# A change to a kernel

A Trainium2 kernel in raw Bass. Each change is traced through the code before it is run; then its result is given, and at the end why.

## The kernel

This version passes the check below. Lines that stand in the diff are not repeated here, as marked.

~~~python
from contextlib import ExitStack
import numpy as np
import concourse.bass as bass
# ... lines 4 to 10 stand in the diff
P = 128
NS, C, L = 128, 64, 1024
# ... lines 13 to 31 stand in the diff
AGG = -(-(C + 1) // AO)
AGG_OUT = [min(AO, C - AO * a) for a in range(AGG)]
MLP_PARTS = {"condt": NS, "w0": D, "w1": D, "w2": KE, "b0": 1, "b1": 1, "fside": 1,
             "smask": 2,
             "parity": 2,
             "pairs": NP,
# ... lines 38 to 44 stand in the diff
            return ctx.enter_context(nc.sbuf_tensor(name, shape, dt))
        def ps(name, shape):
# ... lines 47 to 61 stand in the diff
        wlo = sb("wlo", [P, 2, G, P], F32R)
        wsum = wraw[:, 0:2 * G].rearrange("p (b g) c -> p b g c", b=2)
        residual = wraw[:, 2 * G:]
        mixw = sb("mixw", [AO * EX, AGG, P])
        mlps = sb("mlps", [P, MLP_COLS])
        cut = dict(zip(MLP_PARTS, np.cumsum([0, *MLP_PARTS.values()])))
# ... lines 68 to 74 stand in the diff
        expv = sb("expv", [P, KE])
        att = sb("att", [P, AO, EX])
# ... lines 77 to 96 stand in the diff
        ycol_made = sem("ycol_made")
        ynat_made = sem("ynat_made")
        mixv_made = sem("mixv_made")
        gam_mm = sem("gam_mm")
# ... lines 101 to 107 stand in the diff
        act_mlp = sem("act_mlp")
        soft = sem("soft")
        beta_mm = sem("beta_mm")
# ... lines 111 to 224 stand in the diff
            act.wait_ge(mm, 1)
# ... lines 226 to 315 stand in the diff
            dve.wait_ge(mm, 3)
            nc.vector.tensor_reduce(negmax[:], sps[:, 2 * NS:2 * NS + KE], AX.X, ALU.max, negate=True).then_inc(soft, 1)
            dve.wait_ge(w_hi, 1)
            nc.vector.tensor_tensor(wlo[:], wsum, whi[:].bitcast(F32), ALU.subtract).then_inc(w_lo, 1)
            dve.wait_ge(act_mlp, 3)
            nc.vector.reciprocal(erec[:], esum[:]).then_inc(soft, 1)
            nc.vector.tensor_copy(att[:, :, 2 * KE], parity[:, 0:1].broadcast_to([P, AO])).then_inc(soft, 1)
            dve.wait_ge(soft, 2)
# ... lines 324 to 356 stand in the diff
                if a >= 2:
                    pe.wait_ge(agg_out, a - 1)
                n = min(AO, C + 1 - AO * a)
# ... lines 360 to 405 stand in the diff
            nc.tensor.matmul(sps[:, NS:2 * NS], w1s, h1[:], start=True, stop=True).then_inc(mm, 1)
            pe.wait_ge(act_mlp, 2)
            nc.tensor.matmul(sps[:, 2 * NS:2 * NS + KE], h2[:], w2s, start=True, stop=False)
            nc.tensor.matmul(sps[:, 2 * NS:2 * NS + KE], ones[0:1], b2s[0:1], start=False, stop=True).then_inc(mm, 1)
            pe.wait_ge(cw_in, 16)
            for k in range(2):
                last = nc.tensor.matmul(gps[:, NP:2 * NP], cws[:, k], condt[:, k::2], start=k == 0, stop=k == 1)
            last.then_inc(beta_mm, 1)
            pe.wait_ge(w_hi, 1)
            conv(0, 0, 0)
            pe.wait_ge(soft, 5)
            nc.tensor.matmul(sps[0:AO * EX, 3 * NS:3 * NS + NP], att[:].rearrange("p o e -> p (o e)"), pairs,
                             start=True, stop=True).then_inc(mm, 1)
            for g in range(1, G):
                conv(0, 0, g)
            pe.wait_ge(soft, 6)
            pe.wait_ge(mix_in, 16)
            for a in range(AGG):
                if a in (3, 5, 7):
# ... lines 425 to 481 stand in the diff
    mix_w[:, :C + 1] = np.concatenate([experts, identity])
    mix_w = mix_w.reshape(EX, AGG, AO, P).transpose(2, 0, 1, 3).reshape(AO * EX, AGG, P)
    mlp = np.zeros((P, MLP_COLS), np.float32)
# ... lines 485 to 498 stand in the diff
    args = [nc.dram_tensor(n, v.shape, mybir.dt.from_np(v.dtype), kind="ExternalInput").ap() for n, v in arrays.items()]
    args.append(nc.dram_tensor("out", (NS, C, L), F32, kind="ExternalOutput").ap())
    build(nc, *args)
    r = run_bass_kernel_spmd(nc, [arrays], core_ids=[0])
    return r.results[0]["out"]
~~~

## The check

Each version is built for the chip and then run in the instruction-level simulator with its race detector on. The run must end, and the outputs must be finite and agree with the reference within bounds. A version can fail by a data race, a semaphore race, a deadlock, NaN or inf, wrong values, a read of memory that it has not written, or a refusal by the build. The simulator fills memory that was never written with NaN and refuses most reads of bytes that still belong to an earlier tile. The race detector takes semaphore waits and drains, with what follows from them, as order. Queue order serves between TensorE's matmuls and transposes, except in the row-tile case below; on another engine it does not order a compute instruction's write after an earlier compute instruction's read, whatever the distance. It also counts as data races, when nothing orders them, two engines on one PSUM bank and 32-partition quadrant, reads included; two matmuls from different row tiles of one tiling mode into one bank and quadrant; and two Pool instructions in which different Q7 cores both read or both write the same 16 partitions, the cores being counted from each operand's start partition. A wait on an engine's compute instruction covers its earlier compute instructions. Most reads of SBUF or PSUM bytes last written under another tensor's name are refused, padding included.

## Change 1, to the kernel above

~~~diff
--- before.py
+++ after.py
@@ -4,7 +4,6 @@
 from concourse import mybir
 F32 = mybir.dt.float32
 F32R = mybir.dt.float32r
-I32 = mybir.dt.int32
 ALU = mybir.AluOpType
 ACT = mybir.ActivationFunctionType
 AX = mybir.AxisListType
@@ -13,19 +12,18 @@
 G, TAPS, PAD = 4, 9, 4
 CG = C // G
 KQ = 4
+CC = CG // KQ
 PH = 8
-NJ = L // PH
-JB = NJ // 32
-CC = CG // KQ
-SG = 2 * G
-S = 4
-NB = NS // S
+S = 8
+NU = NS // S
+NB = 2 * NU
 PR = S // 2
 NP = NS // 2
+H = L // 2
+NJ = H // PH
 KE = 8
 D = 128
-XW = PAD + L
-TJ = NJ + 1
+XW = L + 2 * PAD
 BANK = 512
 EX = 2 * KE + 1
 AO = P // EX
@@ -38,7 +36,7 @@
              "turn": AO,
              "ones": P, "b2": KE}
 MLP_COLS = sum(MLP_PARTS.values())
-def build(nc, x, conv_w, mlp, cond_w, mix_w, edge_bits, out):
+def build(nc, x, conv_w, mlp, cond_w, mix_w, out):
     ctx = ExitStack()
     with ctx:
         def sb(name, shape, dt=F32):
@@ -47,15 +45,14 @@
             return ctx.enter_context(nc.psum_tensor(name, shape, F32))
         def sem(name):
             return ctx.enter_context(nc.semaphore(name))
-        xin = [sb(f"xin{i}", [P, PR, XW]) for i in range(2)]
-        xcol = sb("xcol", [P, JB, PH, CC, PR, SG])
-        xph = [sb(f"xph{i}", [P, S, G, TJ]) for i in range(2)]
-        xhi = [sb(f"xhi{i}", [P, S, G, TJ], F32R) for i in range(2)]
-        xlo = [sb(f"xlo{i}", [P, S, G, TJ], F32R) for i in range(2)]
-        ycol = sb("ycol", [P, PR * JB, PH * CC, 2, G])
-        ynat = [sb(f"ynat{i}", [P, PR, L]) for i in range(2)]
+        xin = [sb(f"xin{i}", [P, CC, XW]) for i in range(2)]
+        xph = [sb(f"xph{i}", [P, NJ + 1, S * G]) for i in range(2)]
+        xhi = [sb(f"xhi{i}", [P, NJ + 1, S * G], F32R) for i in range(2)]
+        xlo = [sb(f"xlo{i}", [P, NJ + 1, S * G], F32R) for i in range(2)]
+        ycol = sb("ycol", [P, 2, NJ // 16, PH // 2, 2, 2, G, CC])
+        ynat = [sb(f"ynat{i}", [P, PH // 2, 2, NJ, 2, 2]) for i in range(2)]
         zout = [sb(f"zout{i}", [P, PR, L]) for i in range(2)]
-        mixt = sb("mixt", [P, CG, G, NP])
+        mixt = sb("mixt", [P, C, NP])
         mixv = [sb(f"mixv{i}", [P, PR, P]) for i in range(2)]
         wraw = sb("wraw", [P, 2 * G + 2, P])
         whi = sb("whi", [P, 2, G, P], F32R)
@@ -68,7 +65,6 @@
         condt, w0s, w1s, w2s, b0s, b1s, fsides, smask, parity, pairs, turn, ones, b2s = (
             mlps[:, cut[n]:cut[n] + MLP_PARTS[n]] for n in MLP_PARTS)
         cws = sb("cws", [P, 2, P])
-        ebits = sb("ebits", [P, 2], I32)
         warm = sb("warm", [P, 1])
         h1, h2 = sb("h1", [P, NS]), sb("h2", [P, NS])
         negmax, esum, erec = sb("negmax", [P, 1]), sb("esum", [P, 1]), sb("erec", [P, 1])
@@ -77,20 +73,16 @@
         attt = sb("attt", [AO * EX, AO, NP])
         beta = sb("beta", [P, 2, NP])
         gam = [sb(f"gam{i}", [P, PR]) for i in range(2)]
-        yps = [ps(f"yps{g}", [P, 2, PR * NJ]) for g in range(G)]
-        zps = ps("zps", [P, L])
+        yps = [ps(f"yps{g}", [P, BANK]) for g in range(G)]
+        zps = ps("zps", [P, 2 * BANK])
         gps = ps("gps", [P, BANK])
         sps = ps("sps", [P, BANK])
         x_in = [sem(f"x_in{i}") for i in range(2)]
         x_first = sem("x_first")
         z_out = [sem(f"z_out{i}") for i in range(2)]
-        mlp_in, cw_in, w_in, e_in, mix_in = (sem(n) for n in (
-            "mlp_in", "cw_in", "w_in", "e_in", "mix_in"))
-        wrapped_0 = sem("wrapped_0")
-        wrapped = sem("wrapped")
-        cols_made = sem("cols_made")
+        mlp_in, cw_in, w_in, mix_in = (sem(n) for n in ("mlp_in", "cw_in", "w_in", "mix_in"))
+        zeroed = sem("zeroed")
         turned = sem("turned")
-        edged = sem("edged")
         hi_made = sem("hi_made")
         lo_made = sem("lo_made")
         conv_done = sem("conv_done")
@@ -101,7 +93,6 @@
         gam_made = sem("gam_made")
         mix_done = sem("mix_done")
         z_made = sem("z_made")
-        zeroed = sem("zeroed")
         w_sum = sem("w_sum")
         w_hi, w_lo = sem("w_hi"), sem("w_lo")
         mm = sem("mm")
@@ -111,114 +102,119 @@
         beta_made = sem("beta_made")
         agg_mm = sem("agg_mm")
         agg_out = sem("agg_out")
-        def x_rows(t, pair):
-            return t.rearrange("(n s) (g c) l -> n c (s g) l", s=2, g=G)[bass.ds(pair, 1)].rearrange(
-                "n c q l -> (n c) q l")
-        def yflat(g):
-            return yps[g][:].rearrange("p s j -> p (s j)")
+        def x_block(u, k, t):
+            return x.rearrange("(u t s) (g k c) l -> u t k (s g) c l", t=2, s=S // 2, k=KQ, c=CC)[
+                bass.ds(u, 1), t, k].rearrange("u q c l -> (u q) c l")
+        def x_places(slot, k, t):
+            return xin[slot][32 * k + t:32 * k + 32:2]
+        def z_rows(u, o):
+            return out.rearrange("(b s) c l -> b (s c) l", s=2)[bass.ds(PR * u + o, 1)].rearrange("b p l -> (b p) l")
+        def columns(v, g, b):
+            return v.rearrange("p j (s g t) -> p g j s t", g=G, t=2)[:, g, b:b + NJ]
         block = ctx.enter_context(nc.Block())
         @block.sync
         def _(sp):
-            def load(n, slot):
-                if not (isinstance(n, int) and n < 2):
-                    sp.wait_ge(cols_made, 2 * n - 2)
-                for r in range(PR):
-                    sp.dma_start(xin[slot][:, r, PAD:], x_rows(x, 2 * n + r)).then_inc(x_in[slot], 16)
-            def store(n, slot, pairs=range(PR)):
-                for r in pairs:
-                    sp.wait_ge(z_made, 2 * n + r + 1)
-                    sp.dma_start(x_rows(out, 2 * n + r), zout[slot][:, r]).then_inc(z_out[slot], 16)
-            for r in range(PR):
-                sp.dma_start(xin[0][:, r, PAD:], x_rows(x, r)).then_inc((x_first, x_in[0])[r], 16)
+            def load(u, slot):
+                if not (isinstance(u, int) and u < 2):
+                    sp.wait_ge(turned, 2 * u - 2)
+                for k in range(KQ):
+                    for t in range(2):
+                        sp.dma_start(x_places(slot, k, t)[:, :, PAD:PAD + L], x_block(u, k, t)).then_inc(x_in[slot], 16)
+            def store(u, slot):
+                for o in range(PR):
+                    sp.wait_ge(z_made, 8 * u + 5 + o)
+                    sp.dma_start(z_rows(u, o), zout[slot][:, o]).then_inc(z_out[slot], 16)
+            for k in range(2):
+                for t in range(2):
+                    sp.dma_start(x_places(0, k, t)[:, :, PAD:PAD + H + PAD],
+                                 x_block(0, k, t)[:, :, 0:H + PAD]).then_inc(x_first, 16)
             sp.dma_start(mlps[:], mlp).then_inc(mlp_in, 16)
-            sp.dma_start(wraw[:], conv_w).then_inc(w_in, 16)
-            load(1, 1)
+            for k in range(KQ):
+                for t in range(2):
+                    sp.dma_start(x_places(0, k, t)[:, :, PAD + H + PAD:PAD + L],
+                                 x_block(0, k, t)[:, :, H + PAD:]).then_inc(x_in[0], 16)
             sp.dma_start(cws[:], cond_w).then_inc(cw_in, 16)
             sp.dma_start(mixw[:], mix_w).then_inc(mix_in, 16)
-            for n in range(2, 6):
-                load(n, n % 2)
+            load(1, 1)
+            load(2, 0)
+            load(3, 1)
             store(0, 0)
-            with sp.Fori(1, NB // 2 - 2) as i:
+            with sp.Fori(1, NU // 2 - 1) as i:
                 for c in range(2):
-                    load(2 * i + c + 4, c)
+                    load(2 * i + c + 2, c)
                     store(2 * i + c - 1, 1 - c)
-            for n in range(NB - 5, NB - 1):
-                store(n, n % 2)
-            store(NB - 1, 1, [0])
+            store(NU - 3, 1)
+            store(NU - 2, 0)
             for h in range(2):
-                sp.wait_ge(z_made, 2 * NB + h)
-                sp.dma_start(x_rows(out, NP - 1)[:, :, BANK * h:BANK * h + BANK],
-                             zout[1][:, 1, BANK * h:BANK * h + BANK]).then_inc(z_out[1], 16)
-            for slot in range(2):
-                sp.wait_ge(z_out[slot], 32 * (NB // 2) + 16 * slot)
+                for o in range(PR):
+                    sp.wait_ge(z_made, 8 * (NU - 1) + PR * h + o + 1)
+                    sp.dma_start(z_rows(NU - 1, o)[:, H * h:H * h + H],
+                                 zout[1][:, o, H * h:H * h + H]).then_inc(z_out[1], 16)
+            sp.wait_ge(z_out[0], 64 * (NU // 2))
+            sp.wait_ge(z_out[1], 64 * (NU // 2) + 64)
         @block.gpsimd
         def _(pool):
             def low(n, slot):
-                for h in range(2):
-                    pool.wait_ge(hi_made, 2 * n + h + 1)
-                    g = slice(2 * h, 2 * h + 2)
-                    nc.gpsimd.tensor_tensor(xlo[slot][:, :, g], xph[slot][:, :, g], xhi[slot][:, :, g].bitcast(F32),
-                                            ALU.subtract).then_inc(lo_made, 1)
-            def matrices(n, slot):
-                if not (isinstance(n, int) and n < 2):
-                    pool.wait_ge(mix_done, 2 * n - 2)
-                for r in range(PR):
+                pool.wait_ge(hi_made, n + 1)
+                nc.gpsimd.tensor_tensor(xlo[slot][:], xph[slot][:], xhi[slot][:].bitcast(F32),
+                                        ALU.subtract).then_inc(lo_made, 1)
+            def matrices(u, slot):
+                if not (isinstance(u, int) and u < 2):
+                    pool.wait_ge(mix_done, 8 * u - 8)
+                for o in range(PR):
                     nc.gpsimd.tensor_tensor(
-                        mixv[slot][:, r].rearrange("p (c s g) -> p c s g", c=CG, s=2),
-                        mixt[:, :, :, bass.ds(2 * n + r, 1)].rearrange("p c g o -> p c o g").broadcast_to([P, CG, 2, G]),
-                        smask.unsqueeze(1).unsqueeze(3).broadcast_to([P, CG, 2, G]),
+                        mixv[slot][:, o].rearrange("p (s c) -> p s c", s=2),
+                        mixt[:, :, bass.ds(PR * u + o, 1)].rearrange("p c b -> p b c").broadcast_to([P, 2, C]),
+                        smask.unsqueeze(2).broadcast_to([P, 2, C]),
                         ALU.mult).then_inc(mixv_made, 1)
             nc.gpsimd.memset(warm[:], 0.0).then_inc(zeroed, 1)
-            for r in range(PR):
-                pool.wait_ge((x_first, x_in[0])[r], 16)
-                nc.gpsimd.tensor_copy(xin[0][:, r, 0:PAD], xin[0][:, r, L:]).then_inc(wrapped_0, 1)
+            for i in range(2):
+                for at in (0, PAD + L):
+                    nc.gpsimd.memset(xin[i][:, :, at:at + PAD], 0.0).then_inc(zeroed, 1)
             low(0, 0)
             low(1, 1)
             pool.wait_ge(agg_out, AGG)
             matrices(0, 0)
             low(2, 0)
             matrices(1, 1)
-            with pool.Fori(1, NB // 2 - 1) as i:
+            low(3, 1)
+            with pool.Fori(1, NU // 2) as i:
                 for c in range(2):
-                    low(2 * i + c + 1, 1 - c)
+                    low(4 * i + 2 * c, 0)
                     matrices(2 * i + c, c)
-            low(NB - 1, 1)
-            matrices(NB - 2, 0)
-            matrices(NB - 1, 1)
+                    low(4 * i + 2 * c + 1, 1)
         @block.scalar
         def _(act):
-            def wrap(n, slot):
-                act.wait_ge(x_in[slot], 16 * n + 16)
-                nc.scalar.activation(xin[slot][:, :, 0:PAD], xin[slot][:, :, L:], ACT.Copy).then_inc(wrapped, 1)
-            def high(n, slot, halves=range(2)):
-                act.wait_ge(edged, n + 1)
-                for h in halves:
-                    if not (isinstance(n, int) and n < 2):
-                        act.wait_ge(conv_done, 4 * n - 6 + 2 * h)
-                    g = slice(2 * h, 2 * h + 2)
-                    nc.scalar.activation(xhi[slot][:, :, g], xph[slot][:, :, g], ACT.Copy).then_inc(hi_made, 1)
-            def bias(n, slot, r):
-                act.wait_ge(gam_mm, 2 * n + r + 1)
-                nc.scalar.activation(gam[slot][:, r:r + 1], gps[:, 2 * slot + r:2 * slot + r + 1], ACT.Identity,
-                                     bias=beta[:, 1, bass.ds(2 * n + r, 1)]).then_inc(gam_made, 1)
-                act.wait_ge(gam_made, 2 * n + r + 1)
-            def place(slot, r, at, product):
-                size = product.shape[1]
-                return nc.scalar.activation(
-                    zout[slot][:, r, at:at + size].rearrange("p (b j q) -> p b q j", j=32, q=PH),
-                    product.rearrange("p (b q j) -> p b q j", j=32, q=PH), ACT.Identity, bias=gam[slot][:, r:r + 1])
-            def evacuate(n, slot, pairs=range(PR)):
-                for r in pairs:
-                    bias(n, slot, r)
-                    act.wait_ge(mix_done, 2 * n + r + 1)
-                    if r == 0 and not (isinstance(n, int) and n < 2):
-                        act.wait_ge(z_out[slot], 32 * (n // 2) if isinstance(n, int) else 16 * n - 16 * slot)
-                    place(slot, r, 0, zps[:]).then_inc(z_made, 1)
+            def high(n, slot):
+                act.wait_ge(turned, n + 1)
+                if not (isinstance(n, int) and n < 2):
+                    act.wait_ge(conv_done, 4 * n - 4)
+                nc.scalar.activation(xhi[slot][:], xph[slot][:], ACT.Copy).then_inc(hi_made, 1)
+            def bias(u, slot, o):
+                act.wait_ge(gam_mm, 4 * u + o + 1)
+                nc.scalar.activation(gam[slot][:, o:o + 1], gps[:, PR * slot + o:PR * slot + o + 1], ACT.Identity,
+                                     bias=beta[:, 1, bass.ds(PR * u + o, 1)]).then_inc(gam_made, 1)
+                act.wait_ge(gam_made, 4 * u + o + 1)
+            def evacuate(u, slot, h):
+                for o in range(PR):
+                    if h == 0:
+                        bias(u, slot, o)
+                    act.wait_ge(mix_done, 8 * u + PR * h + o + 1)
+                    if h == 0 and o == 0 and not (isinstance(u, int) and u < 2):
+                        act.wait_ge(z_out[slot], 32 * u - 32 * slot)
+                    nc.scalar.activation(
+                        zout[slot][:, o, H * h:H * h + H].rearrange("p (j u v) -> p u j v", u=4, v=2),
+                        zps[:, BANK * (o % 2):BANK * (o % 2) + BANK].rearrange("p (u j v) -> p u j v", u=4, v=2),
+                        ACT.Identity, bias=gam[slot][:, o:o + 1]).then_inc(z_made, 1)
             def gather(a):
                 act.wait_ge(agg_mm, a + 1)
-                nc.scalar.activation(mixt[:].rearrange("p c g b -> p (c g b)")[:, AO * NP * a:AO * NP * a + NP * AGG_OUT[a]],
+                nc.scalar.activation(mixt[:].rearrange("p c b -> p (c b)")[:, AO * NP * a:AO * NP * a + NP * AGG_OUT[a]],
                                      zps[:, BANK * (a % 2):BANK * (a % 2) + NP * AGG_OUT[a]], ACT.Copy).then_inc(agg_out, 1)
-            act.dma_start(ebits[:], edge_bits).then_inc(e_in, 16)
+            for k in range(2, KQ):
+                for t in range(2):
+                    act.dma_start(x_places(0, k, t)[:, :, PAD:PAD + H + PAD],
+                                  x_block(0, k, t)[:, :, 0:H + PAD]).then_inc(x_first, 16)
+            act.dma_start(wraw[:], conv_w).then_inc(w_in, 16)
             act.wait_ge(zeroed, 1)
             nc.scalar.activation(warm[:], warm[:], ACT.Gelu)
             act.wait_ge(mlp_in, 16)
@@ -226,90 +222,62 @@
             nc.scalar.activation(h1[:], sps[:, 0:NS], ACT.Gelu, bias=b0s).then_inc(act_mlp, 1)
             act.wait_ge(mm, 2)
             nc.scalar.activation(h2[:], sps[:, NS:2 * NS], ACT.Gelu, bias=b1s).then_inc(act_mlp, 1)
-            high(0, 0, [0])
+            high(0, 0)
             act.wait_ge(w_sum, 1)
             nc.scalar.activation(whi[:], wsum, ACT.Copy).then_inc(w_hi, 1)
             act.wait_ge(soft, 1)
             nc.scalar.activation(expv[:], sps[:, 2 * NS:2 * NS + KE], ACT.Exp, bias=negmax[:],
                                  accum_out=esum[:]).then_inc(act_mlp, 1)
-            wrap(1, 1)
-            high(0, 0, [1])
-            wrap(2, 0)
-            high(1, 1)
             act.wait_ge(beta_mm, 1)
             nc.scalar.activation(beta[:, 0], gps[:, NP:2 * NP], ACT.Identity, bias=fsides).then_inc(beta_made, 1)
-            wrap(3, 1)
+            high(1, 1)
             for a in range(AGG):
                 gather(a)
             last = BANK * ((AGG - 1) % 2) + NP * AGG_OUT[-1]
             nc.scalar.activation(beta[:, 1], zps[:, last:last + NP], ACT.Copy).then_inc(beta_made, 1)
             high(2, 0)
             act.wait_ge(beta_made, 2)
-            def around(n, slot):
-                wrap(n + 4, slot)
-                evacuate(n, slot)
-                high(n + 3, 1 - slot)
-            for n in range(2):
-                around(n, n)
-            with act.Fori(1, NB // 2 - 2) as i:
+            evacuate(0, 0, 0)
+            high(3, 1)
+            evacuate(0, 0, 1)
+            with act.Fori(1, NU - 1, 2) as i:
                 for c in range(2):
-                    around(2 * i + c, c)
-            evacuate(NB - 4, 0)
-            high(NB - 1, 1)
-            evacuate(NB - 3, 1)
-            evacuate(NB - 2, 0, [0])
-            bias(NB - 2, 0, 1)
-            act.wait_ge(mix_done, 2 * NB - 2)
-            place(0, 1, 0, yflat(0))
-            place(0, 1, BANK, yflat(1)).then_inc(z_made, 1)
-            evacuate(NB - 1, 1, [0])
-            bias(NB - 1, 1, 1)
-            for h in range(2):
-                act.wait_ge(mix_done, 2 * NB + h)
-                place(1, 1, BANK * h, yflat(2 + h)).then_inc(z_made, 1)
+                    high(2 * i + 2 * c + 2, 0)
+                    evacuate(i + c, 1 - c, 0)
+                    high(2 * i + 2 * c + 3, 1)
+                    evacuate(i + c, 1 - c, 1)
+            evacuate(NU - 1, 1, 0)
+            evacuate(NU - 1, 1, 1)
         @block.vector
         def _(dve):
-            def columns(n, slot, r):
-                if isinstance(n, int) and n < 1:
-                    dve.wait_ge(wrapped_0, r + 1)
-                elif r == 0:
-                    dve.wait_ge(wrapped, n)
-                    dve.wait_ge(turned, n)
+            def phases(n, slot, h, u_slot):
+                if isinstance(n, int) and n == 0:
+                    dve.wait_ge(zeroed, 5)
+                    dve.wait_ge(x_first, 128)
+                elif h == 0:
+                    dve.wait_ge(x_in[u_slot], 32 * n + 128 - 64 * u_slot)
+                elif isinstance(n, int) and n == 1:
+                    dve.wait_ge(x_in[0], 128)
+                if not (isinstance(n, int) and n < 2):
+                    dve.wait_ge(lo_made, n - 1)
                 nc.vector.transpose(
-                    xcol[:, :, :, :, r].rearrange("q b p c h -> q (b p) c h"),
-                    xin[slot][:, r, 0:L].rearrange("q (b j p) -> q b p j", j=32, p=PH)).then_inc(cols_made, 1)
-            def phases(n, slot):
-                dve.wait_ge(cols_made, 2 * n + 2)
-                if not (isinstance(n, int) and n < 2):
-                    dve.wait_ge(lo_made, 2 * n - 2)
-                nc.vector.transpose(
-                    xph[slot][:, :, :, 0:NJ].rearrange("q s g (b j) -> q b (s g) j", j=32),
-                    xcol[:].rearrange("q b p c r h -> q b (r h) (p c)")).then_inc(turned, 1)
-            def edges(n, slot):
-                v = xph[slot][:].bitcast(I32).rearrange("q s g j -> q j (s g)")
-                dve.wait_ge(turned, n + 1)
-                nc.vector.tensor_tensor(v[:, NJ::-NJ], v[:, 0:1].broadcast_to([P, 2, S * G]),
-                                        ebits[:].unsqueeze(2).broadcast_to([P, 2, S * G]),
-                                        ALU.bitwise_and).then_inc(edged, 1)
+                    xph[slot][:],
+                    xin[u_slot][:, :, H * h:H * h + H + PH].rearrange("q c (j p) -> q j c p", p=PH)).then_inc(turned, 1)
             def y_columns(n, g):
                 dve.wait_ge(conv_done, 4 * n + g + 1)
                 if g == 0 and not (isinstance(n, int) and n < 1):
                     dve.wait_ge(ynat_made, n)
-                nc.vector.transpose(ycol[:, :, :, :, g].rearrange("q b c s -> q s b c"),
-                                    yps[g][:].rearrange("q s (b j) -> q s b j", j=32)).then_inc(ycol_made, 1)
+                nc.vector.transpose(
+                    ycol[:, :, :, :, :, :, g].rearrange("p m j u v s c -> p m s (j u v) c"),
+                    yps[g][:].rearrange("p (j s t) -> p s j t", s=S // 2, t=2)).then_inc(ycol_made, 1)
             def y_natural(n, slot):
                 dve.wait_ge(ycol_made, 4 * n + 4)
                 if not (isinstance(n, int) and n < 2):
-                    dve.wait_ge(mix_done, 2 * n - 2)
-                nc.vector.transpose(ynat[slot].rearrange("q r c -> q (r c)"),
-                                    ycol[:].rearrange("q b c s g -> q (b c s g)")).then_inc(ynat_made, 1)
-            def ahead(n, slot):
-                for r in range(PR):
-                    columns(n, slot, r)
-                phases(n, slot)
-                edges(n, slot)
-            dve.wait_ge(e_in, 16)
-            ahead(0, 0)
+                    dve.wait_ge(mix_done, 4 * n - 4)
+                nc.vector.transpose(
+                    ynat[slot][:].rearrange("p u m (j i) v t -> p (u m j) v i t", i=16),
+                    ycol[:].rearrange("p m j u v s g c -> p u (m j) (v s g c)")).then_inc(ynat_made, 1)
+            phases(0, 0, 0, 0)
             dve.wait_ge(w_in, 16)
             nc.vector.tensor_tensor(wsum, wsum, residual.unsqueeze(2).broadcast_to([P, 2, G, P]),
                                     ALU.add).then_inc(w_sum, 1)
@@ -324,33 +292,26 @@
             for k in range(2):
                 nc.vector.tensor_scalar(att[:, :, KE * k:KE * k + KE], expv[:].unsqueeze(1).broadcast_to([P, AO, KE]),
                                         erec[:], parity[:, k:k + 1], ALU.mult, ALU.mult).then_inc(soft, 1)
-            for r in range(PR):
-                columns(1, 1, r)
+            phases(1, 1, 1, 0)
             dve.wait_ge(mm, 4)
             nc.vector.tensor_tensor(attt[:], sps[0:AO * EX, 3 * NS:3 * NS + NP].unsqueeze(1).broadcast_to([AO * EX, AO, NP]),
                                     turn[0:AO * EX].unsqueeze(2).broadcast_to([AO * EX, AO, NP]), ALU.mult).then_inc(soft, 1)
-            phases(1, 1)
-            edges(1, 1)
-            def step(n, slot, more=True):
+            def step(n, h, u_slot, more=True):
+                y_columns(n, 0)
+                y_columns(n, 1)
                 if more:
-                    columns(n + 2, slot, 0)
-                y_columns(n, 0)
-                if more:
-                    columns(n + 2, slot, 1)
-                for g in range(1, G):
-                    y_columns(n, g)
-                if more:
-                    phases(n + 2, slot)
-                y_natural(n, slot)
-                if more:
-                    edges(n + 2, slot)
-            for n in range(2):
-                step(n, n)
-            with dve.Fori(1, NB // 2 - 1) as i:
+                    phases(n + 2, h, h, u_slot)
+                y_columns(n, 2)
+                y_columns(n, 3)
+                y_natural(n, h)
+            step(0, 0, 1)
+            step(1, 1, 1)
+            with dve.Fori(1, NU - 1, 2) as i:
                 for c in range(2):
-                    step(2 * i + c, c)
-            for n in range(NB - 2, NB):
-                step(n, n % 2, more=False)
+                    for h in range(2):
+                        step(2 * i + 2 * c + h, h, c)
+            for h in range(2):
+                step(NB - 2 + h, h, 0, more=False)
         @block.tensor
         def _(pe):
             def aggregate(a):
@@ -360,46 +321,33 @@
                 nc.tensor.matmul(zps[:, BANK * (a % 2):BANK * (a % 2) + NP * n].rearrange("p (o b) -> p o b", o=n),
                                  mixw[:, a], attt[:, 0:n], start=True, stop=True).then_inc(agg_mm, 1)
             def conv(n, slot, g):
-                if g % 2 == 0:
-                    pe.wait_ge(hi_made, 2 * n + g // 2 + 1)
+                if g == 0:
+                    pe.wait_ge(hi_made, n + 1)
                 if not (isinstance(n, int) and n < 1):
                     pe.wait_ge(ycol_made, 4 * n - 3 + g)
                 for i, (w, v) in enumerate([(whi, xhi), (wlo, xhi), (whi, xlo)]):
                     if i == 1 and isinstance(n, int) and n + g < 1:
                         pe.wait_ge(w_lo, 1)
-                    if i == 2 and g % 2 == 0:
-                        pe.wait_ge(lo_made, 2 * n + g // 2 + 1)
+                    if i == 2 and g == 0:
+                        pe.wait_ge(lo_made, n + 1)
                     for b in range(2):
-                        last = nc.tensor.matmul(yps[g][:].rearrange("p s (r j) -> p s r j", r=PR), w[:, b, g],
-                                                v[slot][:, :, g, b:b + NJ].rearrange("p (r s) j -> p s r j", r=PR),
-                                                start=i + b == 0, stop=i == 2 and b == 1)
+                        last = nc.tensor.matmul(yps[g][:].rearrange("p (j s t) -> p j s t", s=S // 2, t=2), w[:, b, g],
+                                                columns(v[slot][:], g, b), start=i + b == 0, stop=i == 2 and b == 1)
                 last.then_inc(conv_done, 1)
-            def mix(n, slot, r, banks=(), each=False):
-                if r == 0:
-                    pe.wait_ge(ynat_made, n + 1)
-                pe.wait_ge(mixv_made, 2 * n + r + 1)
-                if isinstance(n, int) and n + r < 1:
-                    pe.wait_ge(beta_made, 2)
-                else:
-                    pe.wait_ge(gam_made, 2 * n + r)
-                nc.tensor.matmul(gps[:, 2 * slot + r:2 * slot + r + 1], mixv[slot][:, r], beta[:, 0, bass.ds(2 * n + r, 1)],
-                                 start=True, stop=True).then_inc(gam_mm, 1)
-                if isinstance(n, int) and n == NB - 1 and r == 0:
-                    pe.wait_ge(z_made, 2 * n - 1)
-                elif not banks and not (isinstance(n, int) and n < 1 and r == 0):
-                    pe.wait_ge(z_made, 2 * n + r)
-                for h in range(2):
-                    last = nc.tensor.matmul(yflat(banks[h]) if banks else zps[:, BANK * h:BANK * h + BANK],
-                                            mixv[slot][:, r], ynat[slot][:, r, BANK * h:BANK * h + BANK],
-                                            start=True, stop=True)
-                    if each or h == 1:
-                        last.then_inc(mix_done, 1)
-            def both(n, slot):
-                conv(n, slot, 2)
-                conv(n, slot, 3)
-                for r in range(PR):
-                    mix(n - 1, 1 - slot, r)
-                    conv(n + 1, 1 - slot, r)
+            def mix(u, slot, h, o):
+                if o == 0:
+                    pe.wait_ge(ynat_made, 2 * u + h + 1)
+                if h == 0:
+                    pe.wait_ge(mixv_made, 4 * u + o + 1)
+                    if isinstance(u, int) and u + o < 1:
+                        pe.wait_ge(beta_made, 2)
+                    nc.tensor.matmul(gps[:, PR * slot + o:PR * slot + o + 1], mixv[slot][:, o],
+                                     beta[:, 0, bass.ds(PR * u + o, 1)], start=True, stop=True).then_inc(gam_mm, 1)
+                if not (isinstance(u, int) and u + h < 1 and o < 2):
+                    pe.wait_ge(z_made, 8 * u + PR * h + o - 1)
+                nc.tensor.matmul(zps[:, BANK * (o % 2):BANK * (o % 2) + BANK].rearrange("p (v f) -> p v f", v=4),
+                                 mixv[slot][:, o], ynat[h][:, :, o % 2, :, :, o // 2].rearrange("p u j v -> p u (j v)"),
+                                 start=True, stop=True).then_inc(mix_done, 1)
             pe.wait_ge(mlp_in, 16)
             nc.tensor.matmul(sps[:, 0:NS], w0s, condt, start=True, stop=True).then_inc(mm, 1)
             pe.wait_ge(act_mlp, 1)
@@ -425,57 +373,61 @@
                     conv(1, 1, (a - 3) // 2)
                 aggregate(a)
             conv(1, 1, 3)
-            for r in range(PR):
-                mix(0, 0, r)
-                conv(2, 0, r)
-            with pe.Fori(1, NB // 2 - 1) as i:
-                both(2 * i, 0)
-                both(2 * i + 1, 1)
-            both(NB - 2, 0)
-            conv(NB - 1, 1, 2)
-            conv(NB - 1, 1, 3)
-            mix(NB - 2, 0, 0)
-            pe.wait_ge(ycol_made, 4 * NB - 2)
-            mix(NB - 2, 0, 1, banks=(0, 1))
-            mix(NB - 1, 1, 0)
-            mix(NB - 1, 1, 1, banks=(2, 3), each=True)
+            for o in range(PR):
+                mix(0, 0, 0, o)
+            def step(n, u, slot, h):
+                conv(n, 1 - h, 0)
+                conv(n, 1 - h, 1)
+                mix(u, slot, h, 0)
+                conv(n, 1 - h, 2)
+                mix(u, slot, h, 1)
+                conv(n, 1 - h, 3)
+                mix(u, slot, h, 2)
+                mix(u, slot, h, 3)
+            step(2, 0, 0, 1)
+            with pe.Fori(1, NU - 1, 2) as i:
+                for c in range(2):
+                    for h in range(2):
+                        step(2 * i + 2 * c + h + 1, i + c, 1 - c, h)
+            step(NB - 1, NU - 1, 1, 0)
+            for o in range(PR):
+                mix(NU - 1, 1, 1, o)
+_p = np.arange(P)
+K_CH = _p // 4 % 4 * CG + _p // 32 * CC + _p % CC
+K_S = _p // 16 % 2
+M_CH, M_S = _p % C, _p // C
 def constants():
-    k, r = np.arange(P) // 32, np.arange(P) % 32
-    phase, cc = r // CC, r % CC
-    alike = (k[:, None] == k) & (cc[:, None] == cc)
-    gap = phase[:, None] - phase
+    k, r = _p // 32, _p % 32
+    phase_in, cc_in = r % PH, r // PH
+    phase_out, cc_out = r // CC, r % CC
+    alike = (k[:, None] == k) & (cc_in[:, None] == cc_out)
+    gap = phase_in[:, None] - phase_out
     residual = np.stack([alike & (gap == TAPS // 2), alike & (gap + PH == TAPS // 2)], 1)
-    s = np.arange(P) // G % 2
-    smask = s[:, None] == np.arange(2)
+    smask = K_S[:, None] == np.arange(2)
     parity = np.arange(NS)[:, None] % 2 == np.arange(2)
     pairs = np.arange(NS)[:, None] // 2 == np.arange(NP)
     turn = np.arange(P)[:, None] // EX == np.arange(AO)
-    ebits = -np.stack([phase < PAD, phase >= PAD], 1).astype(np.int32)
-    return residual.astype(np.float32), smask, parity, pairs, turn, ebits
-def rows(v):
-    v = v.reshape(-1, G, CG).transpose(0, 2, 1)[:, :, None, :]
-    return np.broadcast_to(v, (v.shape[0], CG, 2, G)).reshape(-1, P)
-def by_sample(v):
-    s = np.arange(P) // G % 2
+    return residual.astype(np.float32), smask, parity, pairs, turn
+def by_sample(v, s):
     return np.stack([np.where(s == k, v, np.zeros_like(v)) for k in range(2)])
 def conv_places(w):
     w = w.reshape(G, KQ, CC, KQ, CC, TAPS).transpose(3, 4, 0, 1, 2, 5)
-    at = np.zeros((KQ, PH, CC, 2, G, KQ, PH, CC), w.dtype)
+    at = np.zeros((KQ, CC, PH, 2, G, KQ, PH, CC), w.dtype)
     for b in range(2):
         for p in range(PH):
             for q in range(PH):
                 if 0 <= p - q + PH * b < TAPS:
-                    at[:, p, :, b, :, :, q, :] = w[..., p - q + PH * b]
+                    at[:, :, p, b, :, :, q, :] = w[..., p - q + PH * b]
     return at.reshape(P, 2 * G, P)
 def kernel(**inputs):
     import concourse.bacc as bacc
     from concourse.bass_utils import run_bass_kernel_spmd
     a = {n: np.asarray(v) for n, v in inputs.items()}
-    residual, smask, parity, pairs, turn, ebits = constants()
-    out_c = a["L1_cond_weight"].reshape(KE, G, CG, C).transpose(0, 2, 1, 3).reshape(KE * C, C)
-    mix_w = by_sample(rows(out_c).reshape(KE, C, P))
-    bias_k = by_sample(rows(a["L1_cond_bias_k"]))[:, :, None]
-    same = rows(np.eye(C, dtype=np.float32).reshape(G, CG, C).transpose(1, 0, 2).reshape(C, C))
+    residual, smask, parity, pairs, turn = constants()
+    out_c = a["L1_cond_weight"].reshape(KE, C, C)[:, :, K_CH]
+    mix_w = by_sample(out_c, K_S)
+    bias_k = by_sample(a["L1_cond_bias_k"][:, M_CH], M_S)[:, :, None]
+    same = np.eye(C, dtype=np.float32)[:, K_CH]
     experts = np.concatenate([mix_w, bias_k], 2).reshape(2 * KE, C + 1, P)
     identity = np.concatenate([same, np.zeros((1, P), np.float32)])[None]
     mix_w = np.zeros((EX, AGG * AO, P), np.float32)
@@ -485,14 +437,14 @@
     at = 0
     for name, v in {
             "condt": a["cond_128"].T, "w0": a["L1_cond_W0"], "w1": a["L1_cond_W1"], "w2": a["L1_cond_W2"],
-            "b0": a["L1_cond_b0"][:, None], "b1": a["L1_cond_b1"][:, None], "fside": rows(a["fside_S_0"]).T,
+            "b0": a["L1_cond_b0"][:, None], "b1": a["L1_cond_b1"][:, None], "fside": a["fside_S_0"][K_CH][:, None],
             "smask": smask, "parity": parity, "pairs": pairs, "turn": turn, "ones": np.ones((1, P)), "b2": a["L1_cond_b2"][None]}.items():
         mlp[:len(v), at:at + MLP_PARTS[name]] = v
         at += MLP_PARTS[name]
     arrays = {
         "x": a["x"], "conv_w": np.concatenate([conv_places(a["L0_cond_weight"]), residual], 1), "mlp": mlp,
-        "cond_w": by_sample(rows(a["L0_cond_c_weight"].T)).transpose(1, 0, 2),
-        "mix_w": mix_w, "ebits": ebits,
+        "cond_w": by_sample(a["L0_cond_c_weight"].T[:, K_CH], K_S).transpose(1, 0, 2),
+        "mix_w": mix_w,
     }
     arrays = {f"in_{n}": np.ascontiguousarray(v) for n, v in arrays.items()}
     nc = bacc.Bacc("TRN2", target_bir_lowering=False, num_devices=1)
~~~

### Trace

**Step 1. The diff in order.**
- Constants: S=8, NU=16, NB=32 half-blocks, PR=4 pairs, NP=64, H=512, NJ=64, XW=1032. `I32` and `edge_bits` go.
- Buffers: xin, xph/xhi/xlo, ycol, ynat and mixt are reshaped; xcol and ebits are removed.
- PSUM: yps is one bank per g, zps two banks; gps and sps are unchanged.
- Semaphores: wrapped_0, wrapped, cols_made, edged and e_in go. `zeroed` now counts five.
- Sync: strided-partition loads, new store counts. Pool: border memsets, whole-tile `low`, new `matrices`. ACT: `high`, `bias`, `evacuate`.
- DVE: one transpose in `phases`, new `y_columns` and `y_natural`.
- PE: `conv` and `mix` rewritten, new loop. Host: K_CH, K_S, M_CH, M_S and weight placement.

**Step 2. Space.** Per partition: xin 33024, the six phase tiles 49920, ycol 8192, ynat 16384, zout 32768, mixt 16384, the rest about 30 KB. That is about 186 KB of roughly 208 KiB. PSUM holds 4+2+1+1 = 8 banks, which fits.

**Step 3. Are xin's bytes all written before DVE reads?** The first loads fill columns 4..519; the second set fills 520..1027; the memsets fill 0..3 and 1028..1031. `phases(0)` reads 0..519 after `zeroed` 5 and `x_first` 128 (four DMAs on sync, four on ACT). `phases(1)` reads 512..1031 after `x_in[0]` 128. For n=2, slot 1, the wait is 64+128-64 = 128; for n=4, slot 0, it is 256; n=6 gives 256. All are full totals. Load 2 waits `turned` 2 and load 4 waits `turned` 6, so slots are not overwritten early. This closes.

**Step 4. Phase layout.** The transpose turns each j's (c p) block of 32 columns into partitions 32k+8c+p, with columns (s g t). `conv_places` uses [KQ, CC, PH, ...], and `constants` has `phase_in = r % PH`. Input column 8j+8b+p is x at 8j+8b+p-4, so the tap is p-q+8b. This matches the code.

**Step 5. Output layout and operand dims.** `y_columns` writes [m 2][s 2][juv 32][c 4]; juv merges at stride 32, since v is 32, u 64 and j 256. Each 32-block is (u v c), which is phase_out*4+cc. `y_natural` writes (u m j) at stride 64, then v, i, t; both sides hold 64 blocks. Each output has four free dimensions. The Trainium skill's SBUF page describes an operand as step/count pairs in a 4-D tensor layout with the partition count separate, so four appears to be encodable; it does not state the transpose's own layout. Partition 32k+16s+4g+c agrees with K_S and K_CH. Pair o has m=o%2, t=o//2, so its samples are 8u+2o+s, which is the row set `z_rows` stores. `evacuate` places (u j v) at 8j+2u+v, as needed.

**Step 6. Reuse of the phase tiles.** `phases(n)` waits `lo_made` n-1; `low(n-2)` had waited for `high(n-2)`. `high(n)` waits `conv_done` 4n-4, which covers conv(n-2). `conv` waits `ycol_made` 4n-3+g before it rewrites yps[g]; for n=2, g=0 that is 5. DVE trips i=1,3,..,13 cover n=2..29 and prepare 4..31, and the last two steps prepare none. Nothing is open here.

**Step 7. zps.** Matmul number q=8u+4h+o writes bank o%2 after `z_made` q-1, which covers evacuation q-2 of that bank. For q=0 and 1, `beta_made` 2 comes after all gathers. ACT evacuating the other bank does not meet it. zout, mixv and ynat waits: `z_out` 64 at u=2, `mix_done` 8u-8, `mix_done` 4n-4. All are right.

**Step 8. gps, which the gam columns share with each other.** Does anything keep PE from writing one column while ACT reads another? The removed `mix` had `pe.wait_ge(gam_made, 2 * n + r)` ahead of the gam matmul. The new `mix` has in its `if h == 0:` branch only:

`pe.wait_ge(mixv_made, 4 * u + o + 1)`, plus `beta_made` for u+o<1, then the matmul to `gps[:, PR * slot + o:...]` with `.then_inc(gam_mm, 1)`.

First trip: `mix(0, 0, 0, 0)` writes gps column 0 and brings `gam_mm` to 1. ACT, in `bias(0, 0, 0)`, passes `act.wait_ge(gam_mm, 1)` and reads gps column 0 into gam. PE goes on to zps bank 0, then to `mix(0, 0, 0, 1)`: it waits `mixv_made` 2 and writes gps column 1.

**Step 9. Could another wait order the two?** `mixv_made` comes from Pool, whose `matrices(0, 0)` waits only `agg_out` (u=0 has no `mix_done` wait), so it says nothing of ACT's bias. The `z_made` wait is skipped for u+h<1, o<2, and in any case stands after the gam matmul. `gam_made` is now waited on only by ACT itself. So ACT's read of column 0 and PE's write of column 1 have no order. Both are in the single gps bank on all four quadrants. The skill's PSUM page says a TensorE write and a ScalarE read in the same bank and quadrant collide even at disjoint columns.

**Step 10. Middle trip.** For u=1, o=2, the wait before z(1,0,1) was `z_made` 8, meaning evacuations 0..7. `bias(1, 1, 1)` comes later on ACT, after evacuation 8. The gam matmul of o=2 is therefore unordered with that read too. At o=1 and o=3 it is the same. The fault recurs in every block.

**Step 11. Does something stop the run first?** DVE, Pool, ACT and PE heads: high(0) needs `turned` 1, conv(0) needs `w_hi`, and both are reachable. high(2) needs `conv_done` 4 and `turned` 3; step(2) on PE comes after. Mix o=2 needs `z_made` 1, from ACT's first evacuation, which precedes high(3). No cycle appears. Sync's load 4 follows store 0, and neither feeds the other. Host shapes such as `fside_S_0` are not printed and are left alone.

**Step 12. Weighing.** Layout, counts and space hold. The one fault is certain in ordering terms: the gam matmul of one pair against ACT's bias read of the previous pair, in the gps bank, first at u=0, o=1. The removed `gam_made` wait was what held them apart. A build refusal of the four-dimension transposes remains a small possibility. The forecast is that the race detector reports a PSUM bank conflict on gps.

Verdict before the run: it fails with a data race (chance of passing: 5 in 100).

### Result

The version failed with a data race.

~~~text
PsumBankConflict: PSUM bank conflict (core 0): Activation READ(gps) and the earlier PE WRITE(gps) both use PSUM bank 6, partitions 0-31, and nothing orders them: the earlier instruction is PE instruction #68 and engine Activation is only synchronized with PE instructions through #66.
Prior Instruction I-1069 :  PE Matmult wait:S[mixv_made]>=2 out=[dt.float32@gps_set+1:[[512, 128], [1, 1]]] in=[dt.float32@beta_set+1:[[128, 128], [1, 1]], dt.float32@mixv0_set+128:[[512, 128], [1, 128]]] start_tensor_calc=True stop_tensor_calc=True tile_size=(128, 128) tile_position=(0, 0)  update:S[gam_mm]++1
Current Instruction I-493 : ACT Activation wait:S[gam_mm]>=1 out=[dt.float32@gam0_set:[[4, 128], [1, 1]]] in=[dt.float32@gps_set:[[512, 128], [1, 1]], dt.float32@beta_set+64:[[128, 128], [1, 1]], 1, 0] func=ActivationFunctionType.Identity  update:S[gam_made]++1
~~~

## Trying a fix

Steps 8 to 10 found this. PE instruction #68, writing `gps` column 1 behind `mixv_made` 2, is the gam matmul of `mix(0, 0, 0, 1)`; the Activation read is `bias(0, 0, 0)`, ordered only through #66. Each gam matmul but the first needs `gam_made` at 4u+o.

~~~diff
--- before.py
+++ after.py
@@ -342,4 +342,6 @@
                     if isinstance(u, int) and u + o < 1:
                         pe.wait_ge(beta_made, 2)
+                    else:
+                        pe.wait_ge(gam_made, 4 * u + o)
                     nc.tensor.matmul(gps[:, PR * slot + o:PR * slot + o + 1], mixv[slot][:, o],
                                      beta[:, 0, bass.ds(PR * u + o, 1)], start=True, stop=True).then_inc(gam_mm, 1)
~~~

`bias(u, slot, o)` brings `gam_made` to 4u+o+1, so a wait for 4u+o holds each gam matmul behind every earlier read of `gps`. The new risk is a cycle: PE at o=1 now waits for `bias(u, slot, 0)`, which follows `high(2u+2)`. That needs conv(2u) and phases(2u+2), both reachable without conv(2u+1). No cycle shows; a later fault hidden by this one is the remaining doubt. Chance of passing: 87 in 100.

The patched version passed the check.

The pass confirms the cause and the `gam_made` wait as a cure; the patched version was not run on a chip. "Each gam matmul but the first needs" it is false: at o=0 with u≥1, `mix(u-1, 1 - slot, 1, 3)` has already waited for `z_made` 8u-2, which follows `bias(u-1, 1 - slot, 3)`. The wait is needed at o=1 to 3.

## Why change 1 failed

The PSUM page of the Trainium skill and the check give the rule: two engines on one bank and quadrant with nothing to order their accesses conflict, reads included, even at disjoint columns. Before the change, `pe.wait_ge(gam_made, 2 * n + r)` held each later gam matmul until ACT had read the previous pair's column. By that page such an overlap raises `PSUM_COLLISION` and mostly corrupts the read, so a chip run can give wrong values.

The trace in hindsight. Steps 8 and 9 decided it: the lost `gam_made` wait, then the search for another wait that might order the pair. The patched version, changed only in the `gam_made` wait, settles the doubt over the four-dimension transposes and the layouts of steps 4 and 5 for the build and simulator, and the host shape of `fside_S_0` that step 11 left open. Step 10's "recurs in every block" was read from the code: the message names one pair, at u=0.

To carry over. When a rewrite of a matmul routine drops a wait, check whether a later matmul writes a PSUM bank and quadrant that another engine may still be reading or writing, at whatever columns, and find the wait that now orders the two.
